# A change to a kernel

A Trainium2 kernel in raw Bass. Each change is traced through the code before it is run; then its result is given, and at the end why.

## The inputs

From the reference program:

~~~python
kernel_name = 'mk_xattn_ffn_d2_seqx_r4_788ec7'
~~~

The reference program's inputs, by name, type and shape:

~~~text
x: float32 [32, 128, 512]
ctx_2048: float32 [32, 128, 512]
L0_xattn_w: float32 [512]
L0_xattn_u: float32 [512]
L0_ffn_Wa: float32 [512, 1536]
L0_ffn_Wp: float32 [512, 512]
L0_ffn_w_std: float32 [16]
L0_ffn_w_rec: float32 [16]
L1_xattn_Wi: float32 [1536, 16]
L1_xattn_bi: float32 [16]
L1_xattn_Wf: float32 [1536, 16]
L1_xattn_bf: float32 [16]
L1_xattn_ln_scale: float32 [512]
L1_ffn_gate_w: float32 [512, 32]
L1_ffn_w_gate: float32 [32, 512, 192]
L1_ffn_w_up: float32 [32, 512, 192]
L1_ffn_w_down: float32 [32, 192, 512]
~~~

## The kernel

This version passes the check below. Parts that the changes do not touch are left out, as marked.

~~~python
from contextlib import ExitStack
import concourse.bass as bass
from concourse import mybir
F32 = mybir.dt.float32
BF16 = mybir.dt.bfloat16
F16 = mybir.dt.float16
U32 = mybir.dt.uint32
ALU = mybir.AluOpType
ACT = mybir.ActivationFunctionType
AX = mybir.AxisListType
P = 128
NEG = -1.0e30
# ... lines 13 to 15 left out
def build(nc, x, ctx_in, w, u, Wa, Wp, w_std, w_rec, Wi, bi, Wf, bf, ln_scale, gate_w, w_gate, w_up,
          w_down, out, NB=None, NE=None):
    B, T, D = x.shape
    H = w_std.shape[0]
    R = 8
    DH = D // H
    DS = DH - R
    KC = D // P
    E = gate_w.shape[1]
    INTER = w_gate.shape[2]
    I2 = INTER - P
    CAP = 2 * (B * T * 8 // E)
# ... lines 28 to 32 left out
    GROUP = 2 * P
    SLOTS = E * CAP
    COLS = SLOTS // P
    WSC = 256.0
    acc_d = nc.dram_tensor("acc_scratch", [TOK + GROUP, D], F32, kind="Internal").ap()
    z_d = nc.dram_tensor("z_scratch", [TOK + GROUP, D], F32, kind="Internal").ap()
    slot_d = nc.dram_tensor("slot_scratch", [SLOTS + P, 2], U32, kind="Internal").ap()
    with ExitStack() as whole:
        def sem(name):
            return whole.enter_context(nc.semaphore(name))
        def sbw(name, shape, dt=F32):
            return whole.enter_context(nc.sbuf_tensor(name, shape, dt))
        ps = whole.enter_context(nc.psum_tensor("ps", [P, 8, 512], F32))
        counts = sbw("counts", [P, E], U32)
        with ExitStack() as ctx:
            def sb(name, shape, dt=F32):
                return ctx.enter_context(nc.sbuf_tensor(name, shape, dt))
            ident = sb("ident", [P, P])
# ... lines 51 to 185 left out
            dve_step = sem("dve_step")
# ... lines 187 to 279 left out
            def _(sp):
# ... lines 281 to 288 left out
                for k in range(KC):
                    for j, (c0, l0) in enumerate([(0, v_end), (q_end, ql_end)]):
                        sp.dma_start(wqk[:, k, j, :, 0:DS],
                                     wa_v[:, k, c0:c0 + H * DS].rearrange("p (h d) -> p h d", h=H)).then_inc(wa_loaded, 16)
# ... lines 293 to 298 left out
                for t_ in (acc_d, z_d):
                    sp.dma_start(t_[TOK:TOK + GROUP, :].rearrange("(p a) d -> p (a d)", p=P), zero[:, :])\
# ... lines 301 to 305 left out
                for a, (W_, c0) in enumerate([(Wi, 0), (Wf, 32)]):
                    v_ = W_.rearrange("(j k p) n -> p j k n", j=3, p=P)
                    for k in range(KC):
                        sp.dma_start(wg[:, 0, k, c0:c0 + H], v_[:, 0, k, :]).then_inc(wg_loaded, 16)
                        sp.dma_start(wg[:, 1, k, c0:c0 + H], v_[:, 1, k, :]).then_inc(wg_loaded, 16)
# ... lines 311 to 315 left out
                def load_x(i):
                    sp.wait_ge(x_free, 1)
                    sp.sem_inc(x_free, -1)
                    sp.dma_start(xt[:, :], x[bass.ds(i, 1)].rearrange("a p d -> p (a d)")).then_inc(x_loaded, 16)
                def load_ctx(i):
                    sp.wait_ge(ct_free, 1)
                    sp.sem_inc(ct_free, -1)
                    sp.dma_start(ct[:, :], ctx_in[bass.ds(i, 1)].rearrange("a p d -> p (a d)")).then_inc(ctx_loaded, 16)
                def store(i):
                    sp.wait_ge(x3_go, 1)
                    sp.sem_inc(x3_go, -1)
                    sp.dma_start(acc_d[bass.ds(i * P, P), :], x3[:, :]).then_inc(x3_stored, 16)
# ... lines 328 to 330 left out
                with sp.Fori(1, nb - 2) as i:
# ... lines 332 to 343 left out
            def _(pool):
                pool.memset(wg[:, :, :, :], 0.0).then_inc(masks_ready, 1)
                pool.memset(ident[:, :], 0.0)
# ... lines 347 to 359 left out
                pool.affine_select(out=ident[:, :], in_=ident[:, :], compare_op=ALU.not_equal, fill=1.0, base=0,
# ... lines 361 to 386 left out
                pool.iota(slot1[:, :], pattern=[[CAP // P, E]], base=1, channel_multiplier=0,
# ... lines 388 to 402 left out
                def weigh_keys():
                    pool.wait_ge(e_ready, 1)
                    pool.sem_inc(e_ready, -1)
                    pool.tensor_tensor(gg[:, :, :], gam[:, :, :], ex[:, :, :], ALU.mult).then_inc(g_ready, 1)
                    pool.tensor_tensor(cc[:, :, :], zc[:, :, :], ex[:, :, :], ALU.mult).then_inc(c_ready, 1)
# ... lines 408 to 423 left out
                def minus_running_max():
                    pool.wait_ge(m_ready, 1)
                    pool.sem_inc(m_ready, -1)
                    for r in range(4):
                        pool.tensor_tensor(bd[0:H, r, :, :], ind[:, r, :].unsqueeze(2).to_broadcast([H, 4, T]),
                                           ncmx[:, :].unsqueeze(1).to_broadcast([H, 4, T]), ALU.mult).then_inc(bd_ready, 1)
                def second_residual():
                    pool.wait_ge(hn_ready, 1)
                    pool.sem_inc(hn_ready, -1)
                    pool.tensor_tensor(hw[:, :], hn[:, :, :].rearrange("p h d -> p (h d)"), lnsc[:, :], ALU.mult).then_inc(pool_step, 1)
# ... lines 434 to 438 left out
                def store_pairs():
                    pool.wait_ge(pairs_ready, 1)
                    pool.sem_inc(pairs_ready, -1)
                    for k in range(8):
                        pool.indirect_dma_start(out=slot_d[:, :], out_offset=bass.IndirectOffsetOnAxis(ap=slots[:, k:k + 1], axis=0),
# ... lines 444 to 451 left out
                def step(ab, cd, pairs, ahead):
# ... lines 453 to 458 left out
                    if pairs is not None:
# ... lines 460 to 464 left out
                    if pairs is not None:
# ... lines 466 to 469 left out
                with pool.Fori(2, nb - 1) as i:
# ... lines 471 to 478 left out
            def _(act):
                act.preload_act_table_set("natural_log_exp_and_others")
# ... lines 481 to 507 left out
                def vT_copy():
                    act.wait_ge(cT_ps, 1)
                    act.sem_inc(cT_ps, -1)
                    act.activation(vT[:, :, :].rearrange("p k t -> p (k t)"), ps[:, 0, :], ACT.Copy).then_inc(vT_ready, 1)
                def xnT_copy():
                    act.wait_ge(xnT_ps, 1)
                    act.sem_inc(xnT_ps, -1)
                    act.activation(xnT[:, :, :].rearrange("p k t -> p (k t)"), ps[:, 3, :], ACT.Copy).then_inc(xnT_ready, 1)
                def k_copy():
                    act.wait_ge(k_ps, 1)
                    act.sem_inc(k_ps, -1)
                    act.activation(ks[:, :, :].rearrange("p k t -> p (k t)"), ps[:, 1, :], ACT.Copy).then_inc(k_ready, 1)
                def v_copy():
                    act.wait_ge(v_ps, 1)
                    act.sem_inc(v_ps, -1)
                    act.activation(vs[:, :], ps[:, 2, :], ACT.Copy).then_inc(v_ready, 1)
                def exps(r):
                    act.wait_ge(nm_ready, 1)
                    act.sem_inc(nm_ready, -1)
                    bank = (3, 0, 1, 3)[r]
                    for c in range(4):
                        a = act.activation(pr[:, r, c, :], ps[:, bank, c * T:(c + 1) * T], ACT.Exp,
                                           bias=nm[:, r, c:c + 1], accum_out=rsum[:, r, c:c + 1])
                    a.then_inc(p_ready, 1)
                def pT_copy(r):
                    act.wait_ge(pT_ps_act, 1)
                    act.sem_inc(pT_ps_act, -1)
                    bank = (2, 0, 1, 3)[r]
                    act.activation(pT[:, r, :, :].rearrange("p c t -> p (c t)"), ps[:, bank, :], ACT.Copy)\
                       .then_inc(pT_ready_act, 1)
                def oT_copy():
                    act.wait_ge(oT_ps, 1)
                    act.sem_inc(oT_ps, -1)
                    act.activation(oT[:, :, :].rearrange("p k t -> p (k t)"), ps[:, 0, :], ACT.Copy).then_inc(oT_ready, 1)
                def qT_copy():
                    act.wait_ge(qT_ps, 1)
                    act.sem_inc(qT_ps, -1)
                    act.activation(qT[:, :, :].rearrange("p k t -> p (k t)"), ps[:, 4, :], ACT.Copy).then_inc(qT_ready, 1)
# ... lines 546 to 580 left out
                def zT_copy(i):
                    act.wait_ge(zT_ps, 1)
                    act.sem_inc(zT_ps, -1)
                    act.activation(zT[:, :, :].rearrange("p k t -> p (k t)"), ps[:, 6, :], ACT.Copy).then_inc(zT_ready, 1)
                    act.dma_start(z_d[bass.ds(i * P, P), :], zn[:, :]).then_inc(zn_stored, 16)
# ... lines 586 to 589 left out
                def x1_copy():
                    act.wait_ge(x1_go, 1)
                    act.sem_inc(x1_go, -1)
                    act.activation(x1[:, :], x1n[:, :], ACT.Copy).then_inc(x1_ready, 1)
# ... lines 594 to 647 left out
                with act.Fori(2, nb - 1) as i:
# ... lines 649 to 652 left out
            def _(pe):
                pe.wait_ge(const_ready, 1)
                pe.sem_inc(const_ready, -1)
                def turn(bank, src, signal):
                    for c in range(4):
                        m = pe.transpose(ps[:, bank, c * P:(c + 1) * P], src(c), ident[:, :])
                    m.then_inc(signal, 1)
# ... lines 660 to 675 left out
                def head_product(j, signal):
# ... lines 677 to 681 left out
                    m.then_inc(signal, 1)
# ... lines 683 to 694 left out
                def scores(r):
                    bank = (3, 0, 1, 3)[r]
                    pe.matmul(ps[:, bank, :], identb[:, :], mask_ts[:, :, :].rearrange("p a t -> p (a t)"),
                              start=True, stop=False, skip_group_check=True)
                    for c in range(4):
                        m = pe.matmul(ps[:, bank, c * T:(c + 1) * T], qs[32 * r:32 * r + 32, c, :],
                                      ks[32 * r:32 * r + 32, c, :], start=False, stop=True, skip_group_check=True)
                    m.then_inc(s_ps, 1)
                def p_turn(r):
                    pe.wait_ge(p_ready, 1)
                    pe.sem_inc(p_ready, -1)
                    bank = (2, 0, 1, 3)[r]
                    turn(bank, lambda c: pr[:, r, c, :], (pT_ps_dve, pT_ps_act)[r % 2])
# ... lines 708 to 753 left out
                def head_sums():
                    pe.wait_ge(efm_ready, 1)
                    pe.sem_inc(efm_ready, -1)
                    pe.transpose(ps[:, 6, 0:H], efm[:, :], ident[0:H, 0:H]).then_inc(nT_ps, 1)
# ... lines 758 to 847 left out
                with pe.Fori(2, nb - 1):
# ... lines 849 to 855 left out
            def _(dve):
# ... lines 857 to 863 left out
                dve.tensor_scalar(nwpos[:, :], wch[:, :], 0.0, -1.0, ALU.max, ALU.mult)
# ... lines 865 to 870 left out
                for k in range(KC):
                    dve.tensor_scalar(zc[:, k, :], steps[:, :], nwpos[:, k:k + 1], uw[:, k:k + 1], ALU.mult, ALU.add).then_inc(dve_step, 1)
# ... lines 873 to 887 left out
                for k in range(KC):
                    dve.tensor_scalar(dtab[:, k, :], onesf[:, :], decay[:, k:k + 1], None, ALU.mult).then_inc(dve_step, 1)
# ... lines 890 to 903 left out
                def norm(n, src, dst, signal):
                    dve.wait_ge((rs0, rs1, rs2, rs3)[n], 1)
                    dve.sem_inc((rs0, rs1, rs2, rs3)[n], -1)
                    dve.tensor_scalar(dst, src, mv[n][:, 0:1], rstd[n][:, 0:1], ALU.subtract, ALU.mult).then_inc(signal, 1)
# ... lines 908 to 925 left out
                dve.tensor_tensor(srl[:, 1, :], srl[:, 3, :], hs_[:, 2, :], ALU.mult).then_inc(dve_step, 1)
                dve.wait_ge(dve_step, 1)
                dve.sem_inc(dve_step, -1)
                dve.tensor_tensor(srl[:, 0, :], srl[:, 0, :], srl[:, 1, :], ALU.subtract).then_inc(dve_step, 1)
# ... lines 930 to 933 left out
                for k in range(KC):
                    low = [wraw[:, (2 * k + j) * H * R:(2 * k + j + 1) * H * R].rearrange("p (h d) -> p h d", h=H)
# ... lines 936 to 939 left out
                    for j in range(2):
                        dve.tensor_tensor(wqk[:, k, j, :, 0:DS], wqk[:, k, j, :, 0:DS],
                                          sst[:, :].unsqueeze(2).to_broadcast([P, H, DS]), ALU.mult)
                        dve.tensor_tensor(tail[j][0], low[1 - j], m_, ALU.mult)
                        a = dve.tensor_tensor(tail[j][1], low[j], n_, ALU.mult)
# ... lines 945 to 952 left out
                    dve.tensor_scalar(wqk[:, k, 0, :, :], wqk[:, k, 0, :, :], QSCALE, None, ALU.mult).then_inc(dve_step, 1)
# ... lines 954 to 957 left out
                for a, c0 in enumerate((0, 32)):
                    dve.tensor_tensor(wg[:, 1, :, c0:c0 + H], wg[:, 1, :, c0:c0 + H],
# ... lines 960 to 963 left out
                def wkv_terms():
# ... lines 965 to 968 left out
                    dve.tensor_tensor(gv[:, :, :], gg[:, :, :], vT[:, :, :], ALU.mult).then_inc(dve_step, 1)
# ... lines 970 to 973 left out
                    dve.tensor_tensor(cv[:, :, :], cc[:, :, :], vT[:, :, :], ALU.mult).then_inc(ctx_used, 1)
                def wkv_scans():
                    dve.tensor_tensor_scan(flat(sq_), flat(dtab), flat(gg), 0.0, ALU.mult, ALU.add)
                    dve.tensor_tensor_scan(flat(sp_), flat(dtab), flat(gv), 0.0, ALU.mult, ALU.add).then_inc(dve_step, 1)
# ... lines 978 to 983 left out
                def wkv_ratio():
# ... lines 985 to 987 left out
                    dve.tensor_tensor(yy[:, :, :], cv[:, :, :], rden[:, :, :], ALU.mult).then_inc(y_ready, 1)
# ... lines 989 to 1000 left out
                def row_max(r):
                    dve.wait_ge(s_ps, 1)
                    dve.sem_inc(s_ps, -1)
                    bank = (3, 0, 1, 3)[r]
                    dve.tensor_reduce(nm[:, r, :], ps[:, bank, :].rearrange("p (c t) -> p c t", c=4), AX.X, ALU.max,
                                      negate=True).then_inc(nm_ready, 1)
                def pT_copy(r):
                    dve.wait_ge(pT_ps_dve, 1)
                    dve.sem_inc(pT_ps_dve, -1)
                    bank = (2, 0, 1, 3)[r]
                    dve.tensor_copy(pT[:, r, :, :].rearrange("p c t -> p (c t)"), ps[:, bank, :]).then_inc(pT_ready_dve, 1)
                def divide_by_row_sums():
# ... lines 1013 to 1017 left out
                    dve.tensor_tensor(on[:, :].rearrange("p (c r d) -> p r c d", c=4, r=4),
                                      ps[:, 2, :].rearrange("p (c r d) -> p r c d", c=4, r=4),
                                      rinv[:, :, :].unsqueeze(3).to_broadcast([P, 4, 4, DH]), ALU.mult).then_inc(on_ready, 1)
# ... lines 1021 to 1028 left out
                def gate_sums():
                    dve.wait_ge(lf_parts, 1)
                    dve.sem_inc(lf_parts, -1)
                    dve.scalar_tensor_tensor(lf[:, :], fg[:, :], 0.0, fl[:, :], ALU.min, ALU.subtract).then_inc(dve_step, 1)
                    dve.wait_ge(dve_step, 1)
                    dve.sem_inc(dve_step, -1)
                    dve.tensor_tensor_scan(cum[:, :], onesf[0:H, :], lf[:, :], 0.0, ALU.mult, ALU.add).then_inc(dve_step, 1)
                    dve.wait_ge(dve_step, 1)
                    dve.sem_inc(dve_step, -1)
                    dve.tensor_tensor(ar[32:32 + H, :], ig[:, :], cum[:, :], ALU.subtract).then_inc(dve_step, 1)
                    dve.wait_ge(dve_step, 1)
                    dve.sem_inc(dve_step, -1)
                    dve.tensor_tensor_scan(cmx[:, :], onesf[32:32 + H, :], ar[32:32 + H, :], -3.0e38, ALU.mult, ALU.max).then_inc(dve_step, 1)
                    dve.wait_ge(dve_step, 1)
                    dve.sem_inc(dve_step, -1)
                    dve.tensor_scalar(ncmx[:, :], cmx[:, :], -1.0, None, ALU.mult).then_inc(m_ready, 1)
# ... lines 1045 to 1048 left out
                def decayed_scores(rs):
                    for r in rs:
# ... lines 1051 to 1054 left out
                        dve.scalar_tensor_tensor(cm[:, r, :, :].rearrange("p c t -> p (c t)"), ps[:, (5, 7)[r % 2], :], QSCALE,
                                                 dm[:, r, :, :].rearrange("p c t -> p (c t)"), ALU.mult, ALU.mult)\
# ... lines 1057 to 1059 left out
                def normalize_heads():
# ... lines 1061 to 1070 left out
                    dve.scalar_tensor_tensor(half[0], raw[:, :, :, DH], -1.0, half[2], ALU.mult, ALU.max).then_inc(dve_step, 1)
# ... lines 1072 to 1082 left out
                    dve.tensor_tensor(hh[:, :, :].rearrange("p (b h) d -> p b h d", b=2), raw[:, :, :, 0:DH],
                                      rn[:, :].rearrange("p (b h) -> p b h", b=2).unsqueeze(3).to_broadcast([P, 2, 8, DH]),
                                      ALU.mult).then_inc(dve_step, 1)
                    dve.wait_ge(dve_step, 1)
                    dve.sem_inc(dve_step, -1)
                def head_mean():
# ... lines 1089 to 1091 left out
                    dve.tensor_scalar(hmu2[:, :], hmu[:, :], 1.0 / DH, None, ALU.mult).then_inc(dve_step, 1)
                    dve.wait_ge(dve_step, 1)
                    dve.sem_inc(dve_step, -1)
                    dve.tensor_tensor(hc[:, :, :], hh[:, :, :], wide(hmu2, DH), ALU.subtract).then_inc(hc_ready, 1)
# ... lines 1096 to 1099 left out
                def head_norm():
                    dve.wait_ge(hrs_ready, 1)
                    dve.sem_inc(hrs_ready, -1)
                    dve.tensor_tensor(hn[:, :, :], hc[:, :, :], wide(hrs, DH), ALU.mult).then_inc(hn_ready, 1)
# ... lines 1104 to 1132 left out
                def make_pairs():
# ... lines 1134 to 1139 left out
                    dve.tensor_scalar(wsel[:, :], er[:, :], r8[:, :], 1.0 / WSC, ALU.mult, ALU.mult).then_inc(dve_step, 1)
                    dve.wait_ge(dve_step, 1)
                    dve.sem_inc(dve_step, -1)
                    dve.scalar_tensor_tensor(kept[:, :], pos[:, :], float(CAP), sel[:, :], ALU.is_lt, ALU.mult)
                    dve.tensor_scalar(key3[:, :], pos[:, :], 0.5 - P / 2, 1.0 / P, ALU.add, ALU.mult).then_inc(dve_step, 1)
                    dve.wait_ge(dve_step, 1)
                    dve.sem_inc(dve_step, -1)
                    dve.scalar_tensor_tensor(key2[:, :], pos[:, :], float(COLS), slot1[:, :], ALU.mult, ALU.add)
# ... lines 1148 to 1150 left out
                    dve.tensor_scalar(key3[:, :], key3[:, :], ROUND, 1.0 - P * COLS, ALU.subtract, ALU.mult).then_inc(dve_step, 1)
# ... lines 1152 to 1156 left out
                    dve.tensor_tensor(key2[:, :], key[:, :], kept[:, :], ALU.mult).then_inc(dve_step, 1)
# ... lines 1158 to 1162 left out
                    dve.tensor_scalar(miss[:, :], keys[:, :], 0.0, trash[:, :], ALU.is_equal, ALU.mult).then_inc(dve_step, 1)
# ... lines 1164 to 1169 left out
                    for k in range(8):
                        a = dve.scalar_tensor_tensor(junk[:, k, :], key2[:, :], keys[:, k:k + 1], wsel[:, :], ALU.is_equal,
                                                     ALU.mult, accum_out=pair[:, k, 1:2].bitcast(F32))
# ... lines 1173 to 1217 left out
                        pT_copy(2)
                    if ahead:
                        first_residual()
                    if cd:
                        third_stats()
                    if ahead:
                        norm(1, x1n[:, :], xn[:, :], xn_ready)
                    if cd:
                        third_norm()
                    if ab:
                        divide_by_row_sums()
                    if cd:
                        router_max()
                        choose()
                    if ab:
                        add_attention()
                    if ahead:
                        dve.sem_inc(x1_go, 1)
                wkv_terms()
                wkv_scans()
                wkv_ratio()
                first_residual()
                norm(1, x1n[:, :], xn[:, :], xn_ready)
                dve.sem_inc(x1_go, 1)
                step(True, False, False, True)
                step(True, True, False, True)
                with dve.Fori(2, nb - 1):
                    step(True, True, True, True)
                step(True, True, True, False)
                step(False, True, True, False)
                take_places()
                make_pairs()
                dve.sem_inc(sel_ready, 1)
                dve.wait_ge(cnt_ps, 1)
                dve.sem_inc(cnt_ps, -1)
                dve.tensor_scalar(cntf[:, :], ps[:, 7, 0:E], float(CAP), 1.0, ALU.min, ALU.max).then_inc(dve_step, 1)
                dve.wait_ge(dve_step, 1)
                dve.sem_inc(dve_step, -1)
                dve.tensor_copy(counts[:, :], cntf[:, :]).then_inc(dve_step, 1)
                dve.wait_ge(dve_step, 1)
                dve.sem_inc(dve_step, -1)
                dve.wait_ge(zn_stored, 16)
                dve.sem_inc(zn_stored, -16)
                dve.wait_ge(pairs_free, 1)
                dve.sem_inc(pairs_free, -1)
        with ExitStack() as ctx:
            def sb(name, shape, dt=F32):
                return ctx.enter_context(nc.sbuf_tensor(name, shape, dt))
            NGRP = CAP // GROUP
            USUAL = NGRP // 2 + 1
            ident = sb("ident2", [P, P])
            zero_i = sb("zero_i", [P, P])
            wst = sb("wst", [P, KC, 2 * INTER])
            wdst = sb("wdst", [P, 2, D])
            wh = sb("wh", [P, 2, KC, 2 * INTER], F16)
            wl = sb("wl", [P, 2, KC, 2 * INTER], F16)
            dh = sb("dh", [P, 2, 2, D], F16)
            dl = sb("dl", [P, 2, 2, D], F16)
            slot_t = sb("slot_t", [P, COLS, 2], U32)
            rare_rows = sb("rare_rows", [P, 2], U32)
            rows_now = sb("rows_now", [P, 2], U32)
            wts_now = sb("wts_now", [P, 2])
            m_add = sb("m_add", [P, 2], U32)
            xg = [sb(f"xg{b}", [P, 2, D]) for b in range(USUAL)]
            xh = sb("xh", [P, KC, GROUP], F16)
            xl = sb("xl", [P, KC, GROUP], F16)
            s1 = sb("s1", [P, GROUP])
            s2 = sb("s2", [I2, GROUP])
            h1 = sb("h1", [P, GROUP])
            h2 = sb("h2", [I2, GROUP])
            hh1 = sb("hh1", [P, GROUP], F16)
            hx2 = sb("hx2", [P, GROUP], F16)
            hl1 = sb("hl1", [P, GROUP], F16)
            y = sb("y", [P, 2, D])
            w_loaded = sem("w_loaded")
            w_staged = sem("w_staged")
            hi_ready = sem("hi_ready")
            hi_down_ready = sem("hi_down_ready")
            slots_loaded = sem("slots_loaded")
            wh_ready0 = sem("wh_ready0")
# ... lines 1298 to 1314 stand in the diff
            copied = sem("copied")
            id_ready = sem("id_ready")
            slots_ready = sem("slots_ready")
            all_added = sem("all_added")
            wh_ready = (wh_ready0, wh_ready1)
            block2 = ctx.enter_context(nc.Block())
            def pairs_of_experts(eng, expert):
                with eng.Fori(0, ne // 2 - 1) as i:
                    for j in range(2):
# ... lines 1324 to 1332 stand in the diff
                    with eng.Fori(USUAL, NGRP) as g:
                        with eng.If(n > g * GROUP):
                            group(g, 1)
            @block2.sync
            def _(sp):
                def load(e):
                    for src, c1_, c2_ in ((w_gate, 0, 2 * P), (w_up, P, 2 * P + I2)):
                        v_ = src[bass.ds(e, 1)].rearrange("a (k p) n -> p (a k) n", p=P)
                        sp.dma_start(wst[:, :, c1_:c1_ + P], v_[:, :, 0:P]).then_inc(w_loaded, 16)
                        sp.dma_start(wst[:, :, c2_:c2_ + I2], v_[:, :, P:INTER]).then_inc(w_loaded, 16)
                    v_ = w_down[bass.ds(e, 1)].rearrange("a i d -> (a i) d")
                    sp.dma_start(wdst[:, 0, :], v_[0:P, :]).then_inc(w_loaded, 16)
                    sp.dma_start(wdst[0:I2, 1, :], v_[P:INTER, :]).then_inc(w_loaded, 16)
                sp.dma_start(slot_t[:, :, :], slot_d[0:SLOTS, :].rearrange("(p s) c -> p s c", p=P)).then_inc(slots_loaded, 16)
                load(0)
                with sp.Fori(1, ne) as e:
                    sp.wait_ge(w_staged, 1)
                    sp.sem_inc(w_staged, -1)
                    load(e)
                sp.wait_ge(w_staged, 1)
                sp.sem_inc(w_staged, -1)
                sp.wait_ge(all_added, 1)
                sp.sem_inc(all_added, -1)
                sp.dma_start(out.rearrange("b t d -> (b t) d"), acc_d[0:TOK, :]).then_inc(copied, 16)
                sp.wait_ge(copied, 16)
            @block2.gpsimd
            def _(pool):
                def gather(b, rows):
                    pool.wait_ge(rows_free[b], 1)
                    pool.sem_inc(rows_free[b], -1)
                    for h in range(2):
                        pool.indirect_dma_start(out=xg[b][:, h, :], out_offset=None, in_=z_d[:, :],
                                                in_offset=bass.IndirectOffsetOnAxis(ap=rows(h), axis=0)).then_inc(landed[b], 16)
                def add_rows():
                    for h in range(2):
                        pool.wait_ge(wy_ready[h], 1)
                        pool.sem_inc(wy_ready[h], -1)
                        pool.indirect_dma_start(out=acc_d[:, :], out_offset=bass.IndirectOffsetOnAxis(ap=m_add[:, h:h + 1], axis=0),
                                                in_=y[:, h, :], in_offset=None, compute_op=ALU.add).then_inc(added[h], 16)
                def group(col, b):
                    gather(b, lambda h: slot_t[:, col + h, 0:1])
                    add_rows()
                def rare_group(col):
                    pool.tensor_copy(rare_rows[:, :], slot_t[:, bass.ds(col, 2), 0]).then_inc(pool_step, 1)
                    pool.wait_ge(pool_step, 1)
                    pool.sem_inc(pool_step, -1)
                    gather(1, lambda h: rare_rows[:, h:h + 1])
                    add_rows()
# ... lines 1381 to 1388 stand in the diff
                        with pool.Fori(USUAL, NGRP) as g:
                            with pool.If(n > g * GROUP):
                                rare_group(c0 + g * 2)
                pool.memset(zero_i[:, :], 0.0)
                for t_ in (hh1, hx2, hl1):
                    pool.memset(t_[:, :], 0.0)
                pool.memset(dh[:, 1, :, :], 0.0)
                pool.memset(dl[:, 1, :, :], 0.0)
                pool.memset(y[:, :, :], 0.0)
                pool.memset(wts_now[:, :], 0.0)
                for t_ in (m_add, rows_now):
                    pool.iota(t_[:, :].bitcast(mybir.dt.int32), pattern=[[P, 2]], base=TOK, channel_multiplier=1).then_inc(pool_step, 1)
                    pool.wait_ge(pool_step, 1)
                    pool.sem_inc(pool_step, -1)
                pool.affine_select(out=ident[:, :], in_=zero_i[:, :], compare_op=ALU.not_equal, fill=1.0, base=0,
                                   pattern=[[-1, P]], channel_multiplier=1).then_inc(pool_step, 1)
                pool.wait_ge(pool_step, 1)
                pool.sem_inc(pool_step, -1)
                pool.sem_inc(id_ready, 2)
                for b in range(USUAL):
                    pool.sem_inc(rows_free[b], 1)
                for h in range(2):
                    pool.sem_inc(wy_ready[h], 1)
                pool.wait_ge(slots_loaded, 16)
                pool.sem_inc(slots_loaded, -16)
                pool.sem_inc(slots_ready, 1)
                for e in range(ne):
                    expert(e)
                add_rows()
                add_rows()
            @block2.tensor
            def _(pe):
                n_landed = [pe.alloc_register(f"n_landed{b}") for b in range(USUAL)]
                for b in range(USUAL):
                    pe.reg_mov(n_landed[b], 0)
# ... lines 1424 to 1476 stand in the diff
            def _(act):
                n_added = act.alloc_register("n_added")
                act.reg_mov(n_added, 0)
                def split_gate_up(j):
                    act.wait_ge(w_loaded, 96)
                    act.sem_inc(w_loaded, -96)
                    act.activation(wh[:, j, :, :], wst[:, :, :], ACT.Copy, scale=WSC).then_inc(hi_ready, 1)
                def split_down(j):
                    act.activation(dh[:, j, 0, :], wdst[:, 0, :], ACT.Copy, scale=WSC)
                    act.activation(dh[I2:2 * I2, j, 1, :], wdst[0:I2, 1, :], ACT.Copy, scale=WSC)
                    act.activation(dh[0:I2, j, 1, :], wdst[0:I2, 1, :], ACT.Copy, scale=WSC).then_inc(hi_down_ready, 1)
                def weigh():
                    act.reg_add(n_added, n_added, 16)
                    added_ = act.snap(n_added, min_val=16, max_val=16 * (E * NGRP + 2))
                    for h in range(2):
                        act.wait_ge(y_ps, 1)
                        act.sem_inc(y_ps, -1)
                        act.wait_ge(added[h], added_)
                        act.activation(m_add[:, h:h + 1], rows_now[:, h:h + 1], ACT.Copy)
                        act.activation(y[:, h, :], ps[:, 5 + h, :], ACT.Copy, scale=wts_now[:, h:h + 1]).then_inc((wy_ready[0], act_step)[h], 1)
                    act.wait_ge(act_step, 1)
                    act.sem_inc(act_step, -1)
                    act.sem_inc(wy_ready[1], 1)
                def note(col):
                    act.activation(rows_now[:, :], slot_t[:, bass.ds(col, 2), 0], ACT.Copy)
# ... lines 1502 to 1516 stand in the diff
                    act.sem_inc(gate2_ps, -1)
                    act.activation(s2[:, :], ps[0:I2, 3, 0:GROUP], ACT.Silu, scale=1.0 / WSC).then_inc(s2_ready, 1)
# ... lines 1519 to 1530 stand in the diff
                act.sem_inc(id_ready, -1)
                act.wait_ge(slots_ready, 1)
                act.sem_inc(slots_ready, -1)
                pairs_of_experts(act, expert)
                weigh()
                act.reg_add(n_added, n_added, 16)
                added_ = act.snap(n_added, min_val=16, max_val=16 * (E * NGRP + 2))
                for h in range(2):
                    act.wait_ge(added[h], added_)
                act.sem_inc(all_added, 1)
            @block2.vector
            def _(dve):
                def split_low(j):
                    dve.wait_ge(hi_ready, 1)
                    dve.sem_inc(hi_ready, -1)
                    dve.scalar_tensor_tensor(wl[:, j, :, :], wst[:, :, :], WSC, wh[:, j, :, :], ALU.mult, ALU.subtract)
                def split_low_down(j):
                    dve.wait_ge(hi_down_ready, 1)
                    dve.sem_inc(hi_down_ready, -1)
                    dve.scalar_tensor_tensor(dl[:, j, 0, :], wdst[:, 0, :], WSC, dh[:, j, 0, :], ALU.mult, ALU.subtract)
                    dve.scalar_tensor_tensor(dl[0:I2, j, 1, :], wdst[0:I2, 1, :], WSC, dh[0:I2, j, 1, :],
                                             ALU.mult, ALU.subtract).then_inc(dve_step, 1)
                    dve.wait_ge(dve_step, 1)
# ... lines 1554 to 1588 stand in the diff
_INS = ['x', 'ctx_2048', 'L0_xattn_w', 'L0_xattn_u', 'L0_ffn_Wa', 'L0_ffn_Wp', 'L0_ffn_w_std', 'L0_ffn_w_rec',
        'L1_xattn_Wi', 'L1_xattn_bi', 'L1_xattn_Wf', 'L1_xattn_bf', 'L1_xattn_ln_scale', 'L1_ffn_gate_w',
        'L1_ffn_w_gate', 'L1_ffn_w_up', 'L1_ffn_w_down']
def kernel(**inputs):
    import numpy as _np
    import concourse.bacc as _bacc
    from concourse import mybir as _mybir
    from concourse.bass_utils import run_bass_kernel_spmd as _run
    nc = _bacc.Bacc("TRN2", target_bir_lowering=False, num_devices=1)
    arrays, args = {}, []
    for name in _INS:
        a = _np.ascontiguousarray(inputs[name])
        arrays[f"in_{name}_dram"] = a
        args.append(nc.dram_tensor(f"in_{name}_dram", a.shape, _mybir.dt.from_np(a.dtype), kind="ExternalInput").ap())
    out = nc.dram_tensor("out_0_dram", (32, 128, 512), _mybir.dt.float32, kind="ExternalOutput").ap()
    build(nc, *args, out)
    r = _run(nc, [arrays], core_ids=[0])
    return r.results[0]["out_0_dram"]
~~~

## The check

Each version is built for the chip and then run in the instruction-level simulator with its race detector on. The run must end, and the outputs must be finite and agree with the reference within bounds. A version can fail by a data race, a semaphore race, a deadlock, NaN or inf, wrong values, a read of memory that it has not written, or a refusal by the build. The simulator fills memory that was never written with NaN and refuses most reads of bytes that still belong to an earlier tile. The race detector takes semaphore waits and drains, with what follows from them, as order. Queue order serves between TensorE's matmuls and transposes, except in the row-tile case below; on another engine it does not order a compute instruction's write after an earlier compute instruction's read, whatever the distance. It also counts as data races, when nothing orders them, two engines on one PSUM bank and 32-partition quadrant, reads included; two matmuls from different row tiles of one tiling mode into one bank and quadrant; and two Pool instructions in which different Q7 cores both read or both write the same 16 partitions, the cores being counted from each operand's start partition. A wait on an engine's compute instruction covers its earlier compute instructions. Most reads of SBUF or PSUM bytes last written under another tensor's name are refused, padding included.

## Change 1, to the kernel above

~~~diff
--- before.py
+++ after.py
@@ -1298,17 +1298,20 @@
             wh_ready1 = sem("wh_ready1")
             landed = [sem(f"rows_landed{b}") for b in range(USUAL)]
             rows_free = [sem(f"rows_free{b}") for b in range(USUAL)]
-            rows_ps = sem("rows_ps")
-            xh_ready = sem("xh_ready")
-            xh_ready_pe = sem("xh_ready_pe")
+            rows_ps_act = sem("rows_ps_act")
+            rows_ps_dve = sem("rows_ps_dve")
+            xh_low_k = sem("xh_low_k")
+            xh_low_k_pe = sem("xh_low_k_pe")
+            xh_high_k_pe = sem("xh_high_k_pe")
             xl_ready = sem("xl_ready")
             gate2_ps = sem("gate2_ps")
             gate_ps = sem("gate_ps")
             up_ps = sem("up_ps")
             s2_ready = sem("s2_ready")
             s_ready = sem("s_ready")
-            hh_ready = sem("hh_ready")
-            hl_ready = sem("hl_ready")
+            hx2_ready = sem("hx2_ready")
+            hh1_ready = sem("hh1_ready")
+            hl1_ready = sem("hl1_ready")
             y_ps = sem("y_ps")
             wy_ready = [sem(f"wy_ready{h}") for h in range(2)]
             added = [sem(f"added{h}") for h in range(2)]
@@ -1324,9 +1327,18 @@
                         expert(2 * i + j, j, True)
                 for j in range(2):
                     expert(ne - 2 + j, j, j == 0)
-            def other_groups(eng, e, group):
-                n = eng.value_load(counts[0:1, bass.ds(e, 1)], min_val=1, max_val=CAP)
-                for g in range(1, USUAL):
+            def count_of(eng, e):
+                return eng.value_load(counts[0:1, bass.ds(e, 1)], min_val=1, max_val=CAP)
+            def rolled_groups(eng, n, group):
+                with eng.Fori(2, USUAL) as g:
+                    with eng.If(n > g * GROUP):
+                        group(g)
+                with eng.If(n > USUAL * GROUP):
+                    with eng.Fori(USUAL, NGRP) as g:
+                        with eng.If(n > g * GROUP):
+                            group(g)
+            def written_out_groups(eng, n, group):
+                for g in range(2, USUAL):
                     with eng.If(n > g * GROUP):
                         group(g, g)
                 with eng.If(n > USUAL * GROUP):
@@ -1381,8 +1393,9 @@
                 def expert(e):
                     c0 = e * (CAP // P)
                     group(c0, 0)
+                    group(c0 + 2, 1)
                     n = pool.value_load(counts[0:1, e:e + 1], min_val=1, max_val=CAP)
-                    for g in range(1, USUAL):
+                    for g in range(2, USUAL):
                         with pool.If(n > g * GROUP):
                             group(c0 + 2 * g, g)
                     with pool.If(n > USUAL * GROUP):
@@ -1424,53 +1437,73 @@
                 def turn(b):
                     pe.reg_add(n_landed[b], n_landed[b], 32)
                     pe.wait_ge(landed[b], pe.snap(n_landed[b], min_val=32, max_val=32 * E * NGRP))
-                    for h in range(2):
-                        for k in range(KC):
-                            m = pe.transpose(ps[:, h, k * P:(k + 1) * P], xg[b][:, h, k * P:(k + 1) * P], ident[:, :])
-                    m.then_inc(rows_ps, 1)
-                def down(j):
-                    pe.wait_ge(hh_ready, 2)
-                    pe.sem_inc(hh_ready, -2)
+                    for bank, signal in ((0, rows_ps_act), (1, rows_ps_dve)):
+                        for n in range(2):
+                            k = 2 * bank + n
+                            for h in range(2):
+                                c0 = n * GROUP + h * P
+                                m = pe.transpose(ps[:, bank, c0:c0 + P], xg[b][:, h, k * P:(k + 1) * P], ident[:, :])
+                        m.then_inc(signal, 1)
+                def down(j, b=None):
+                    pe.wait_ge(hx2_ready, 2)
+                    pe.sem_inc(hx2_ready, -2)
                     for h in range(2):
                         o, t = ps[:, 5 + h, :], slice(h * P, h * P + P)
-                        pe.matmul(o, hh1[:, t], dh[:, j, 0, :], start=True, stop=False)
-                        pe.matmul(o, hh1[:, t], dl[:, j, 0, :], start=False, stop=False)
+                        m = pe.matmul(o, hx2[:, t], dh[:, j, 1, :], start=True, stop=False)
+                        if h == 0 and b is not None:
+                            m.then_inc(rows_free[b], 1)
                         pe.matmul(o, hx2[0:I2, t], dl[0:I2, j, 1, :], start=False, stop=False)
-                    pe.wait_ge(hl_ready, 2)
-                    pe.sem_inc(hl_ready, -2)
+                    pe.wait_ge(hh1_ready, 1)
+                    pe.sem_inc(hh1_ready, -1)
                     for h in range(2):
                         o, t = ps[:, 5 + h, :], slice(h * P, h * P + P)
-                        pe.matmul(o, hl1[:, t], dh[:, j, 0, :], start=False, stop=False)
-                        pe.matmul(o, hx2[:, t], dh[:, j, 1, :], start=False, stop=True).then_inc(y_ps, 1)
+                        pe.matmul(o, hh1[:, t], dh[:, j, 0, :], start=False, stop=False)
+                        pe.matmul(o, hh1[:, t], dl[:, j, 0, :], start=False, stop=False)
+                    pe.wait_ge(hl1_ready, 1)
+                    pe.sem_inc(hl1_ready, -1)
+                    for h in range(2):
+                        o, t = ps[:, 5 + h, :], slice(h * P, h * P + P)
+                        pe.matmul(o, hl1[:, t], dh[:, j, 0, :], start=False, stop=True).then_inc(y_ps, 1)
                 def gate_up(j):
-                    pe.wait_ge(xh_ready_pe, 1)
-                    pe.sem_inc(xh_ready_pe, -1)
-                    for c0, dst, signal in ((2 * P, 3, gate2_ps), (0, 2, gate_ps), (P, 4, up_ps)):
+                    def with_xh(c0, dst):
                         for k in range(KC):
                             pe.matmul(ps[:, dst, 0:GROUP], wh[:, j, k, c0:c0 + P], xh[:, k, :], start=(k == 0), stop=False)
                             pe.matmul(ps[:, dst, 0:GROUP], wl[:, j, k, c0:c0 + P], xh[:, k, :], start=False, stop=False)
-                        if dst == 3:
-                            pe.wait_ge(xl_ready, 1)
-                            pe.sem_inc(xl_ready, -1)
+                    def with_xl(c0, dst, signal):
                         for k in range(KC):
                             m = pe.matmul(ps[:, dst, 0:GROUP], wh[:, j, k, c0:c0 + P], xl[:, k, :], start=False,
                                           stop=(k == KC - 1))
                         m.then_inc(signal, 1)
+                    pe.wait_ge(xh_low_k_pe, 1)
+                    pe.sem_inc(xh_low_k_pe, -1)
+                    pe.wait_ge(xh_high_k_pe, 1)
+                    pe.sem_inc(xh_high_k_pe, -1)
+                    with_xh(2 * P, 3)
+                    with_xh(0, 2)
+                    pe.wait_ge(xl_ready, 1)
+                    pe.sem_inc(xl_ready, -1)
+                    with_xl(2 * P, 3, gate2_ps)
+                    with_xl(0, 2, gate_ps)
+                    with_xh(P, 4)
+                    with_xl(P, 4, up_ps)
                 def expert(e, j, more):
                     turn(0)
-                    down(1 - j)
+                    down(1 - j, 0)
                     pe.wait_ge(wh_ready[j], 1)
                     pe.sem_inc(wh_ready[j], -1)
                     gate_up(j)
                     def group(g, b):
                         turn(b)
-                        down(j)
+                        down(j, b)
                         gate_up(j)
-                    other_groups(pe, e, group)
+                    group(1, 1)
+                    n = count_of(pe, e)
+                    written_out_groups(pe, n, group)
                 pe.wait_ge(id_ready, 1)
                 pe.sem_inc(id_ready, -1)
-                pe.sem_inc(hh_ready, 2)
-                pe.sem_inc(hl_ready, 2)
+                pe.sem_inc(hx2_ready, 2)
+                pe.sem_inc(hh1_ready, 1)
+                pe.sem_inc(hl1_ready, 1)
                 pairs_of_experts(pe, expert)
                 down(1)
             @block2.scalar
@@ -1502,15 +1535,12 @@
                     act.activation(wts_now[:, :], slot_t[:, bass.ds(col, 2), 1].bitcast(F32), ACT.Copy).then_inc(act_step, 1)
                     act.wait_ge(act_step, 1)
                     act.sem_inc(act_step, -1)
-                def group(col, b, split=None):
-                    act.wait_ge(rows_ps, 1)
-                    act.sem_inc(rows_ps, -1)
-                    act.sem_inc(rows_free[b], 1)
-                    for h in range(2):
-                        a = act.activation(xh[:, :, h * P:(h + 1) * P], ps[:, h, :].rearrange("p (k t) -> p k t", k=KC), ACT.Copy)
-                    a.then_inc(xh_ready, 1)
+                def group(col, split=None):
+                    act.wait_ge(rows_ps_act, 1)
+                    act.sem_inc(rows_ps_act, -1)
+                    act.activation(xh[:, 0:2, :], ps[:, 0, :].rearrange("p (k t) -> p k t", k=2), ACT.Copy).then_inc(xh_low_k, 1)
                     if split is not None:
-                        split_gate_up(split)
+                        split()
                     weigh()
                     note(col)
                     act.wait_ge(gate2_ps, 1)
@@ -1519,12 +1549,13 @@
                     act.wait_ge(gate_ps, 1)
                     act.sem_inc(gate_ps, -1)
                     act.activation(s1[:, :], ps[:, 2, 0:GROUP], ACT.Silu, scale=1.0 / WSC).then_inc(s_ready, 1)
-                    if split is not None:
-                        split_down(split)
                 def expert(e, j, more):
                     c0 = e * (CAP // P)
-                    group(c0, 0, split=(1 - j if more else None))
-                    other_groups(act, e, lambda g, b: group(c0 + g * 2, b))
+                    group(c0, (lambda: split_gate_up(1 - j)) if more else None)
+                    group(c0 + 2, (lambda: split_down(1 - j)) if more else None)
+                    n = count_of(act, e)
+                    rolled_groups(act, n, lambda g: group(c0 + g * 2))
+                act.preload_act_table_set("silu_and_others")
                 split_gate_up(0)
                 split_down(0)
                 act.wait_ge(id_ready, 1)
@@ -1554,35 +1585,40 @@
                     dve.sem_inc(dve_step, -1)
                     dve.sem_inc(wh_ready[j], 1)
                     dve.sem_inc(w_staged, 1)
-                def gated(up, s, hi, full, low):
-                    dve.scalar_tensor_tensor(hi, up, 1.0 / WSC, s, ALU.mult, ALU.mult).then_inc(hh_ready, 1)
+                def gated(up, s, hi, hi_signal, full, low, low_signal):
+                    dve.scalar_tensor_tensor(hi, up, 1.0 / WSC, s, ALU.mult, ALU.mult).then_inc(hi_signal, 1)
                     dve.scalar_tensor_tensor(full, up, 1.0 / WSC, s, ALU.mult, ALU.mult).then_inc(dve_step, 1)
                     dve.wait_ge(dve_step, 1)
                     dve.sem_inc(dve_step, -1)
-                    dve.tensor_tensor(low, full, hi, ALU.subtract).then_inc(hl_ready, 1)
+                    dve.tensor_tensor(low, full, hi, ALU.subtract).then_inc(low_signal, 1)
                 def group(split=None):
-                    dve.wait_ge(xh_ready, 1)
-                    dve.sem_inc(xh_ready, -1)
-                    dve.sem_inc(xh_ready_pe, 1)
-                    for h in range(2):
-                        a = dve.tensor_tensor(xl[:, :, h * P:(h + 1) * P], ps[:, h, :].rearrange("p (k t) -> p k t", k=KC),
-                                              xh[:, :, h * P:(h + 1) * P], ALU.subtract)
-                    a.then_inc(xl_ready, 1)
+                    dve.wait_ge(rows_ps_dve, 1)
+                    dve.sem_inc(rows_ps_dve, -1)
+                    dve.tensor_copy(xh[:, 2:4, :], ps[:, 1, :].rearrange("p (k t) -> p k t", k=2)).then_inc(xh_high_k_pe, 1)
+                    dve.wait_ge(xh_low_k, 1)
+                    dve.sem_inc(xh_low_k, -1)
+                    dve.sem_inc(xh_low_k_pe, 1)
+                    dve.tensor_tensor(xl[:, 0:2, :], ps[:, 0, :].rearrange("p (k t) -> p k t", k=2), xh[:, 0:2, :],
+                                      ALU.subtract).then_inc(dve_step, 1)
+                    dve.wait_ge(dve_step, 1)
+                    dve.sem_inc(dve_step, -1)
+                    dve.tensor_tensor(xl[:, 2:4, :], ps[:, 1, :].rearrange("p (k t) -> p k t", k=2), xh[:, 2:4, :],
+                                      ALU.subtract).then_inc(xl_ready, 1)
                     if split is not None:
-                        split_low(split)
+                        split()
                     dve.wait_ge(s2_ready, 1)
                     dve.sem_inc(s2_ready, -1)
-                    gated(ps[I2:2 * I2, 3, 0:GROUP], s2[:, :], hx2[0:I2, :], h2[:, :], hx2[I2:2 * I2, :])
+                    gated(ps[I2:2 * I2, 3, 0:GROUP], s2[:, :], hx2[0:I2, :], hx2_ready, h2[:, :], hx2[I2:2 * I2, :], hx2_ready)
                     dve.wait_ge(s_ready, 1)
                     dve.sem_inc(s_ready, -1)
                     dve.wait_ge(up_ps, 1)
                     dve.sem_inc(up_ps, -1)
-                    gated(ps[:, 4, 0:GROUP], s1[:, :], hh1[:, :], h1[:, :], hl1[:, :])
-                    if split is not None:
-                        split_low_down(split)
+                    gated(ps[:, 4, 0:GROUP], s1[:, :], hh1[:, :], hh1_ready, h1[:, :], hl1[:, :], hl1_ready)
                 def expert(e, j, more):
-                    group(split=(1 - j if more else None))
-                    other_groups(dve, e, lambda g, b: group())
+                    group((lambda: split_low(1 - j)) if more else None)
+                    group((lambda: split_low_down(1 - j)) if more else None)
+                    n = count_of(dve, e)
+                    rolled_groups(dve, n, lambda g: group())
                 split_low(0)
                 split_low_down(0)
                 pairs_of_experts(dve, expert)
~~~

### Trace

1. The diff, hunk by hunk.
 - Semaphores: `rows_ps` splits into `rows_ps_act`/`rows_ps_dve`; `xh_ready*` becomes `xh_low_k`, `xh_low_k_pe`, `xh_high_k_pe`; `hh_ready`/`hl_ready` become `hx2_ready`, `hh1_ready`, `hl1_ready`.
 - `other_groups` becomes `count_of`, `rolled_groups`, `written_out_groups`; group 1 is now unconditional on every engine.
 - Pool: `group(c0 + 2, 1)` before the value_load.
 - PE: `turn` lays banks 0 and 1 out by k; `down` is reordered and increments `rows_free[b]`; `gate_up` is reordered.
 - ACT: one copy of bank 0 to `xh[:, 0:2]`; split callbacks; a table preload.
 - DVE: copies bank 1 to `xh[:, 2:4]`; two subtractions; signals of `gated` renamed.

2. Loop helpers. After the hunk, `written_out_groups` keeps the tail `with eng.Fori(USUAL, NGRP) as g: with eng.If(n > g * GROUP): group(g, 1)`. CAP = 2·(4096·8/E), for example E=16 gives CAP 4096, NGRP 16, USUAL 9; E=32 gives 2048, 8, 5; E=64 gives 1024, 4, 3. `rolled_groups` runs g = 2..USUAL-1 by `Fori(2, USUAL)`, then USUAL..NGRP-1. Both run the same set of g. Pool's `range(2, USUAL)` and its rare loop match. If NGRP were 1, `xg[1]` would still need USUAL ≥ 2. The width of slots admits group 1 when CAP ≥ 512, and wts and rows lie in the printed `slot_t` columns.

3. Group 1 unconditional: are its slots valid when n ≤ 256? Slots not filled by pairs must hold the trash rows. Group 0 already covers slots past n whenever n < 256, and an expert's tail group may be partial, so such unfilled slots were already initialized for gathers. The initialization of `slot_d` is in left-out lines; the region loaded is all `SLOTS`, so a whole-slot initialization is implied by tensor loads that the simulator would read as unwritten. The padding index lies in TOK..TOK+255, and `p` indexes with two columns give 256 distinct rows in a group only if initialized so; scatter-add to trash rows of finite zeros weighed by 0 is harmless. Are duplicates in one DMA a race? Groups of n=1 already do 255 paddings. Closed.

4. Pool register bound: `n_landed` max is 32·E·NGRP, unchanged. `n_added` max 16·(E·NGRP+2): runs are at most E·NGRP groups. Closed. `col` for ACT: `c0 + g * 2` with Fori g is what rare groups used; `bass.ds(c0 + 2, 2)` is fine.

5. `turn`. Bank 0: k=0,1, with c0 = n·256+h·128, so 0,128,256,384. Bank 1: k=2,3. `rearrange("p (k t) -> p k t", k=2)` gives [P,2,256], matching `xh[:, 0:2, :]`. The transposes of the next group overwrite banks 0 and 1. Readers of bank 0: ACT's copy and DVE's subtraction; of bank 1: DVE copy and DVE subtraction. PE's previous `gate_up` waits `xl_ready` before ending, and that wait covers the second subtraction and DVE's earlier ones. ACT's copy of bank 0 was seen through `xh_low_k` by DVE, then `xh_low_k_pe`. So WAR closes.

6. Bank conflicts within a group. ACT reads bank 0 after `rows_ps_act`; PE then writes bank 1, a different bank. DVE reads bank 1 after `rows_ps_dve`; DVE reads bank 0 only after `xh_low_k`, which is ACT's completed copy. ACT never reads bank 1. Closed.

7. `xh` writes. ACT writes `xh[:, 0:2]` of group g+1 after `rows_ps_act`, incremented by a PE transpose issued after all of group g's matmuls reading `xh`. The increment covers PE's earlier instructions. DVE's read of `xh` in group g's first subtraction against ACT's new write: PE waited `xl_ready` before those transposes. Closed. DVE's write of `xh[:, 2:4]` follows `rows_ps_dve`, likewise. `xl` write: PE's `with_xl` reads precede the next `turn`. Closed.
 DVE's second subtraction reads `xh[:, 2:4]` written by its own copy: the `dve_step` increment on the first subtraction covers the earlier copy. Closed.
 PE's read of `xh[:, 2:4]` waits `xh_high_k_pe`, and of the low half `xh_low_k_pe`, a `dve.sem_inc` executed by the sequencer after its wait on ACT's completion. The value passes through. The increment of `xh_high_k_pe` is by completion of the copy. Closed.

8. `dve_step` value: in `group`, inc 1, wait, dec. With `split_low` the instruction carries no increment. With `split_low_down` it increments, waits and then `sem_inc(wh_ready[j], 1)` and `w_staged`. Balanced. Does `split_low`'s result reach PE? Its instruction is covered by the later `dve_step` wait in `split_low_down`. Closed.

9. Split order. ACT group 0 does `split_gate_up(1-j)`, group 1 does `split_down(1-j)`. DVE follows the same order. `hi_ready` and `hi_down_ready` are one each per expert. ACT writes `wh[:, 1-j]`, read by PE in expert e-1, groups all done before this expert's `turn(0)`; ACT waited `rows_ps_act` of it. Closed. `dh[:, 1-j]` is read by `down(1 - j)` after `turn(0)` of expert e. ACT now writes it in group 1 after `rows_ps_act` of `turn(1)`, which follows `down(1-j)`. Closed. `dl[:, 1-j]` is written by DVE in group 1 after its own `rows_ps_dve`. Closed.
 `wl[:, 1-j]` written in group 0 by DVE: PE's reads from expert e-1 precede `turn(0)`. Closed.
 `wst` reload: `w_staged` after both splits, ACT reads covered by `hi_ready` and `hi_down_ready`. `w_loaded` 96: six DMAs of 16, and `load(e)` waits for `w_staged`, so no mixing. The last expert (`more` false) does not split.

10. `down` order and counts. `hx2_ready` gets 1 from `hi` and 1 from `low` per group; wait 2. `hh1_ready` 1, `hl1_ready` 1. PE's initial `sem_inc` is 2,1,1 for the first dummy `down(1 - j, 0)`. Can wait-2 on `hx2_ready` be met by different increments? Next-group increments need `gate2_ps` from a later PE matmul, so no. First `down(1)` reads `hx2`, `dh[:, 1]`, `dl[0:I2, 1, 1]`. Before, `down(1)` read `dl[:, 1, 0]` as well; `pool.memset(dh[:, 1, :, :])` and `dl` cover them, and `id_ready` orders them. Accumulation: start on the first matmul, stop on `hl1`. Banks 5 and 6 have interleaved groups in separate banks. Closed.

11. WAR on `hx2`, `hh1`, `hl1`. DVE writes `hx2` of group g after `s2_ready`, after `gate2_ps`, after PE's `down`. Closed. `hh1` after `up_ps`. `s2` and `h2`: ACT writes `s2` in the next group after `gate2_ps`, which PE reaches after its `down` waits `hx2_ready` 2. The second `gated` read is before `low`, covered. `s1`: ACT writes after `gate_ps`, past `down`'s `hl1_ready`. Closed.

12. `gate_up` banks. Bank 3 is written by `with_xh(2 * P, 3)` while DVE may still read the previous group's bank 3? PE's `down` waited `hx2_ready` 2. ACT reads of bank 3 gave `s2_ready` before DVE. Bank 2: ACT's read signals `s_ready`; DVE passed it before `hh1_ready`. Bank 4 likewise through `hl1_ready`. Bank 3 group open while bank 2 starts: separate banks. After `gate2_ps`, PE writes only banks 2 and 4. Closed. Bank 3 lanes: `wh[:, j, k, 256:384]` is 128 columns, as before.

13. `rows_free[b]` now incremented by the first matmul of `down`, completion covering the earlier transposes in PE order, which read `xg[b]`. Pool waits 1 and subtracts 1; initial `pool.sem_inc` 1. The final `down(1)` has b None. Are the increments ordered against Pool's `sem_inc(rows_free[b], -1)`? Pool's consume of gather t precedes landing, which precedes `turn`, then the matmul. The `landed` wait is on the DMA issued after. Rare groups use b=1 and `gather(1, ...)`, while group 1 also b=1; written_out's rare passes 1. Match.

14. Deadlock through the delayed `rows_free`: `down` in group g waits `hx2_ready` of group g-1, which needs DVE and ACT work. ACT group g does `weigh()` before `note`, waiting `y_ps` from `down`, and `added[h]`, Pool's scatter. Pool order: gather(g), `add_rows()`. `add_rows` waits `wy_ready` from `weigh`; two initial plus two at the end cover the skew. `added[h]` for `weigh` number t requires t scatters. Pool's scatter t follows gather t, which waits for `rows_free[b]`. With b=1 repeated in the rare groups, gather g needs `down` of group g-1 to have started, issued before ACT's `weigh` g-1. Nothing later is needed. For rare group g, PE `down` g-1 waits DVE's g-2. Closed.
 ACT at group 0 with `split_gate_up` before `weigh`: needs `w_loaded` of e+1, which needs `w_staged` of e, given in DVE's group 1 of the preceding expert. DVE reaches there without later needs. Closed.

15. Wait values: `n_added` advances as before. `wts_now` writes: `note` increments `act_step` and waits, and `weigh`'s reads were waited for through `act_step`. Bank 5 and 6: PE's `down` of the next group writes them while ACT reads? `down` g+1 waits `hx2_ready` of group g; that follows `s2_ready` g, which ACT issues after `weigh` g. Closed.
 The value `added` of `weigh` 1: first scatter only adds zeros to trash rows.

16. `act.preload_act_table_set("silu_and_others")`: block 1 uses the same call with another set name. The Trainium skill names `exp_and_others` style sets but does not list a Silu set; Silu is a function of the engine. Whether the name exists is not shown. Its place precedes both activations Copy (in every set) and Silu.

17. DVE legality. `tensor_tensor` with one PSUM input and F16 SBUF input is legal. `tensor_copy` PSUM F32 to F16 SBUF is legal. `value_load` moved after two groups reads `counts`, written in block 1. Reading inside no loop difference. Rolled bodies with static semaphore names need no register for b on ACT or DVE; `weigh` uses `reg_add` and `snap` in Fori, as the rare loop did.

18. Weighing: the riskiest new access is DVE's bank 0 read beside ACT's read, closed by `dve.wait_ge(xh_low_k, 1)`; next, `xg[b]` reuse, closed by PE in-order completion. Residual doubts are the table-set name and the unseen padding of the slots. The forecast is that it passes.

Verdict before the run: it passes the check (chance of passing: 82 in 100).

### Result

The version passed the check. It also gave the right result on a Trainium2 chip.

## Why change 1 passed

A near version failed with a data race:

~~~text
RaceCondition: Single-core race (core 0)
READ(wh) without proper synchronization with prior op WRITE(wh) which is Activation instruction #1893, but this READ is only synchronized with Activation instructions through #1892.
Prior Instruction I-10564 : ACT Activation out=[dt.float16@wh_set+1536:[[3072, 128], [1, 1536]]] in=[dt.float32@wst_set:[[1536, 128], [1, 1536]], 0, 256, 0] func=ActivationFunctionType.Copy  update:S[hi_ready]++1
[cut]
~~~

From that version to this one:

~~~diff
--- before.py
+++ after.py
@@ -1500,8 +1500,4 @@
                     n = count_of(pe, e)
                     written_out_groups(pe, n, group)
-                    with pe.If(n > USUAL * GROUP):
-                        with pe.Fori(USUAL, NGRP) as g:
-                            with pe.If(n > g * GROUP):
-                                group(g, 1)
                 pe.wait_ge(id_ready, 1)
                 pe.sem_inc(id_ready, -1)
~~~

The place most easily broken is the reuse of `wh[:, j]`. ACT refills `wh[:, 1 - j]` in group 0 of an expert. It is ordered after PE's reads for the previous expert only because `rows_ps_act` comes from this expert's `turn(0)`, issued after them. So PE must run exactly as many groups as ACT, DVE and Pool. `written_out_groups(pe, n, group)` already contains the tail `with eng.Fori(USUAL, NGRP) as g:`, and `rolled_groups` and Pool's loops cover the same g.

The near version ran that tail a second time on PE. When an expert has `n > USUAL * GROUP`, the extra `turn(1)` takes the rows gathered for the next expert's group 1. ACT takes its signal as that expert's group 0, copies `xh`, then runs `split_gate_up`. The extra `gate_up(j)` waits only for the `xh` copies before its first reads of `wh`, and later for `xl_ready`, which does not cover the split; yet it reads the half being refilled. The message fits: the write starts at `wh_set+1536` of a 3072-element row, half j=1, and updates `hi_ready`. The reader is ordered only through #1892, likely the `xh` copy with `xh_low_k`. The message does not name the reader; it is likely a PE matmul of the extra group of an odd expert. The deciding rule is from the code and message: one `xh` signal covers ACT only up to that copy.

The trace in hindsight. The forecast was right. Step 2 (`Both run the same set of g`) with step 9's order on `wh` decided it. 
Step 4: "Pool register bound: n_landed" is false; `n_landed` is allocated by `pe.alloc_register`. 
Step 10: "Before, `down(1)` read `dl[:, 1, 0]` as well" is false as a contrast; the new `down` still multiplies `hh1[:, t]` by `dl[:, j, 0, :]`. Pool's memset of `dl[:, 1, :, :]` covers that read. 
Step 3 rested on left-out lines for the padding slots and leaned on partly filled groups; the run shows no fault there for these inputs. Step 16 left the name `silu_and_others` open; the build accepted it.

To carry over. When group loops are moved into helpers, count the passes of every engine for a full, a partial and an overflowing expert: one extra pass on one engine shifts every later handshake and undoes the order that protects a two-half weight buffer.
